# Reassignment of the PSUM banks between the row transposes and the second-layernorm transposes, with a new order of the router work on TensorE and ScalarE

A Trainium2 kernel in raw Bass, reviewed for correctness before it was run.

## The reference

~~~python
import numpy as np
import jax
import jax.numpy as jnp
def _softmax(x, axis=-1):
    return jax.nn.softmax(x, axis=axis)
def _gelu(x):
    return jax.nn.gelu(x, approximate=True)
def _silu(x):
    return jax.nn.silu(x)
def _sigmoid(x):
    return jax.nn.sigmoid(x)
def _layernorm(x, axis=-1, eps=1e-05):
    m = jnp.mean(x, axis=axis, keepdims=True)
    v = jnp.var(x, axis=axis, keepdims=True)
    return (x - m) / jnp.sqrt(v + eps)
def _scatter_add(tgt, idx, src, axis=0):
    return tgt.at[idx].add(src)
def _segment_sum(src, seg, n):
    return jax.ops.segment_sum(src, seg, n)
kernel_name = 'mk_xattn_ffn_d1_seqx_r4_9dc47b'
def setup_inputs(seed: int=0):
    np.random.seed(seed)
    _w = jnp.asarray
    def _rec_inputs():
        import jax
        import jax.numpy as jnp
        _rk = jax.random.key(seed)
        x = -0.000125 + 0.9999 * jax.random.normal(jax.random.fold_in(_rk, 1), (4, 512, 512), jnp.float32)
        _lenS = 512 - jax.random.randint(jax.random.fold_in(_rk, 7), (4,), 0, max(1, 512 // 4) + 1, jnp.int32)
        _lenS2 = 512 - jax.random.randint(jax.random.fold_in(_rk, 8), (4,), 0, max(1, 512 // 4) + 1, jnp.int32)
        _ctx_2048P = jax.random.normal(jax.random.fold_in(_rk, 11), (4, 16, 512), jnp.float32)
        _ctx_2048c = jax.random.dirichlet(jax.random.fold_in(_rk, 511), 0.3 * jnp.ones((16,), jnp.float32), (4, 512))
        _ctx_2048t = jnp.einsum('bsk,bkd->bsd', _ctx_2048c, _ctx_2048P)
        _ctx_2048t = _ctx_2048t * jax.lax.rsqrt(jnp.mean(jnp.square(_ctx_2048t)) + 1e-12) * 0.953939
        ctx_2048 = -0.000514642 + 1.00011 * (_ctx_2048t + 0.3 * jax.random.normal(jax.random.fold_in(_rk, 611), (4, 512, 512), jnp.float32))
        _validS = jnp.arange(512)[None, :] < _lenS[:, None]
        _validS2 = jnp.arange(512)[None, :] < _lenS2[:, None]
        _causal = jnp.tril(jnp.ones((512, 512), dtype=bool))
        mask_BxS2_bk0 = jnp.logical_not(jnp.broadcast_to(_validS2[:, :], (4, 512)))
        return (x, ctx_2048, mask_BxS2_bk0)
    x, ctx_2048, mask_BxS2_bk0 = _rec_inputs()
    def _L0_xattn_setup():
        import jax, jax.numpy as jnp
        import numpy as np
        key = jax.random.key(seed)
        k1, k2, k3 = jax.random.split(key, 3)
        B, S, D, M = (8, 512, 512, 128)
        hidden_states = jax.random.normal(k1, (B, S, D), dtype=jnp.float32)
        memory_tokens = jax.random.normal(k2, (B, M, D), dtype=jnp.float32)
        memory_mask = jax.random.randint(k3, (B, M), 0, 2).astype(jnp.bool_)
        return {'hidden_states': hidden_states, 'memory_tokens': memory_tokens, 'memory_mask': memory_mask}
    _L0_xattn_all = _L0_xattn_setup()
    _L0_xattn_in = {k: v for k, v in _L0_xattn_all.items() if k in ()}
    del _L0_xattn_all
    def _L0_ffn_setup():
        import jax, jax.numpy as jnp
        import numpy as np
        NUM_EXPERTS = 8
        TOP_K = 2
        key = jax.random.key(seed)
        ks = jax.random.split(key, 5)
        B, L, D, H = (2, 512, 512, 1024)
        return {'layer_input': jax.random.normal(ks[0], (B, L, D), jnp.float32), 'router_weight': jax.random.normal(ks[1], (NUM_EXPERTS, D), jnp.float32) * 0.02, 'w_in': jax.random.normal(ks[2], (NUM_EXPERTS, 2 * H, D), jnp.float32) * 0.02, 'w_out': jax.random.normal(ks[3], (NUM_EXPERTS, D, H), jnp.float32) * 0.02, 'bias': jax.random.normal(ks[4], (D,), jnp.float32) * 0.02}
    _L0_ffn_all = _L0_ffn_setup()
    _L0_ffn_in = {k: v for k, v in _L0_ffn_all.items() if k in ('router_weight', 'w_in', 'w_out', 'bias')}
    del _L0_ffn_all
    return {'x': x, 'ctx_2048': ctx_2048, 'mask_BxS2_bk0': mask_BxS2_bk0, 'L0_ffn_router_weight': _L0_ffn_in['router_weight'], 'L0_ffn_w_in': _L0_ffn_in['w_in'], 'L0_ffn_w_out': _L0_ffn_in['w_out'], 'L0_ffn_bias': _L0_ffn_in['bias']}
def reference(x, ctx_2048, mask_BxS2_bk0, L0_ffn_router_weight, L0_ffn_w_in, L0_ffn_w_out, L0_ffn_bias):
    import jax
    import jax.numpy as jnp
    def _L0_xattn_ref(hidden_states, memory_tokens, memory_mask):
        import jax, jax.numpy as jnp
        import numpy as np
        B, S, D = hidden_states.shape
        scale = 1.0 / jnp.sqrt(jnp.asarray(D, hidden_states.dtype))
        scores = jnp.einsum('bsd,bmd->bsm', hidden_states, memory_tokens) * scale
        neg_inf = jnp.asarray(-1e+30, scores.dtype)
        scores = jnp.where(memory_mask[:, None, :], scores, neg_inf)
        attn = jax.nn.softmax(scores, axis=-1)
        readout = jnp.einsum('bsm,bmd->bsd', attn, memory_tokens)
        valid_b = jnp.any(memory_mask, axis=-1)
        out = jnp.where(valid_b[:, None, None], readout, jnp.zeros_like(readout))
        return out
    def _L0_ffn_ref(layer_input, router_weight, w_in, w_out, bias):
        import jax, jax.numpy as jnp
        import numpy as np
        NUM_EXPERTS = 8
        TOP_K = 2
        B, L, D = layer_input.shape
        x = layer_input.reshape(-1, D)
        T = x.shape[0]
        logits = (x @ router_weight.T).astype(jnp.float32)
        top_vals, top_idx = jax.lax.top_k(logits, TOP_K)
        top_gates = jax.nn.softmax(top_vals, axis=1).astype(x.dtype)
        dense_gates = jnp.zeros((T, NUM_EXPERTS), x.dtype)
        dense_gates = dense_gates.at[jnp.arange(T)[:, None], top_idx].set(top_gates)
        def expert_step(acc, ew):
            wi, wo, g = ew
            h = x @ wi.T
            a, b = jnp.split(h, 2, axis=-1)
            o = jax.nn.silu(a) * b @ wo.T
            return (acc + g[:, None] * o, None)
        acc, _ = jax.lax.scan(expert_step, jnp.zeros_like(x), (w_in, w_out, dense_gates.T))
        return acc.reshape(B, L, D) + bias
    x = x + _L0_xattn_ref(_layernorm(x, axis=-1), ctx_2048, mask_BxS2_bk0)
    x = x + _L0_ffn_ref(_layernorm(x, axis=-1), L0_ffn_router_weight, L0_ffn_w_in, L0_ffn_w_out, L0_ffn_bias)
    return x
_drawn_inputs = setup_inputs
def setup_inputs(seed=0):
    import zlib
    import numpy as np
    out = dict(_drawn_inputs(seed))
    spreads = {}
    factors = {'L0_ffn_bias': 3.397}
    for name, (base, spread) in spreads.items():
        noise = np.random.default_rng([zlib.crc32(name.encode()), seed]).standard_normal(out[name].shape)
        drawn = base * np.exp(spread * noise) if base else spread * noise
        out[name] = jnp.asarray(drawn.astype(out[name].dtype))
    for name, factor in factors.items():
        out[name] = (out[name] * factor).astype(out[name].dtype)
    return out
~~~

## The kernel before

This version passed the check below.

Parts that the change does not touch are left out, as marked.

~~~python
from contextlib import ExitStack
import concourse.bass as bass
from concourse import mybir
P = 128
F32 = mybir.dt.float32
F32R = mybir.dt.float32r
F16 = mybir.dt.float16
I32 = mybir.dt.int32
ALU = mybir.AluOpType
ACT = mybir.ActivationFunctionType
AX = mybir.AxisListType.X
TOP_K = 2
HI, LO = 0, 1
PASSES = ((HI, HI), (HI, LO), (LO, HI))
CHUNKS = 4
LN_EPS = 1e-5
NEG = -1e30
LOWEST = -3.0e38
def xattn_moe_kernel(nc, x, ctx_rows, ctx_cols, mask, router_cols, w_in, w_out, bias, out):
    T, D = x.shape
    B, M, _ = ctx_rows.shape
    E = router_cols.shape[1]
    KD = D // P
    KM = M // P
    TT = T // P
    TB = TT // B
    WI = w_in.shape[3]
    WO = w_out.shape[3]
    CF = WI // KD
    CG = CF // 2
    KS = CG // P
    SLOT_TILES = (TOP_K * T - E) // P + E
    SLOTS_T = SLOT_TILES + 2 + SLOT_TILES % 2
    SCALE = float(D) ** -0.5
    assert T % P == 0 and D == 512 and M == 512 and KS == 2 and TB == 4 and WO == KS * D and B % 2 == 0
    xn_dram = nc.dram_tensor("xn_rows", (T, D), F32, kind="Internal").ap()
    with ExitStack() as ctx:
        def sb(name, shape, dt=F32):
            return ctx.enter_context(nc.sbuf_tensor(name, shape, dt))
        def sem(name):
            return ctx.enter_context(nc.semaphore(name))
# ... lines 42 to 44 left out
        win = sb("win", [P, 2, CHUNKS, WI], F32R)
        wout = sb("wout", [P, 2, CHUNKS, WO], F32R)
        raw_in = sb("raw_in", [P, CHUNKS, WI])
        raw_out = sb("raw_out", [P, CHUNKS, WO])
        rows = sb("rows", [P, 2, D])
        rowsT = [sb(f"rowsT{i}", [P, 2, KD, P], F32R) for i in range(2)]
        work = sb("work", [P, 2, D])
        probs = sb("probs", [P, 2, D])
# ... lines 53 to 55 left out
        earlier = sb("earlier", [P, P])
        router = sb("router", [P, KD, E])
        mvs = sb("mvs", [P, 2 * TB, 2])
        rstd = sb("rstd", [P, 2 * TB])
# ... lines 60 to 73 left out
        in_use = sb("in_use", [1, 1], I32)
        sink_act, sink_dve, sink_pool = (sb(f"sink_{e}", [P, 2 * CHUNKS]) for e in ("act", "dve", "pool"))
        gate_in, gate_out = sb("gate_in", [P, TT]), sb("gate_out", [P, TT])
        slots, lanes, tiles = (sb(n, [P, TOP_K, TT]) for n in ("slots", "lanes", "tiles"))
# ... lines 78 to 86 left out
        CTXW = 2 * 2 * KD * M
        def ctx_part(par, kind, part, k):
            off = kind * 2 * KD * M + part * KD * M + k * M
            return win_flat[:, bass.ds(par * CTXW + off, M)]
        probsT = [wout_flat[:, i * 2 * M:(i + 1) * 2 * M].rearrange("p (h k q) -> p h k q", h=2, k=KM)
                  for i in range(2)]
        MASK_AT = 4 * M
# ... lines 94 to 98 left out
        CT = TOP_K * TT
        lane_hot = hot[:, 0:CT * P].rearrange("p (q l) -> p q l", l=P)
        tile_hot = hot[:, CT * P:CT * (P + 3 * SLOTS_T)].rearrange("p (q i l) -> p q i l", i=3, l=SLOTS_T)
        tables = work[:].rearrange("p h d -> p (h d)").rearrange("p (i e t) -> p i e t", e=E, t=TT)
        (logits_et, both_et, before_et, upto_et, top1_et, top2_et, eq_et, _) = (tables[:, i, :, :] for i in range(8))
        tile_is = work[:].rearrange("p h d -> p (h d)")[:, 0:TT * SLOTS_T].rearrange("p (t l) -> p t l", l=SLOTS_T)
        small = rows[:, 1, 0:P]
        small_plan = rows[:, 1, P:P + E * SLOTS_T]
        plan_f = probs[0:1, 1, 0:7 * SLOTS_T].rearrange("p (i t) -> p i t", i=7)
        ctx_raw = [raw_in[:, 2, :].rearrange("p (k m) -> p k m", k=KD),
                   raw_in[:, 3, :].rearrange("p (k m) -> p k m", k=KD)]
        rows2 = raw_out[:, 0, :].rearrange("p (j d) -> p j d", j=2)
        rows2T = raw_out[:, 1, :].rearrange("p (j k q) -> p j k q", j=2, k=KD)
        mask_i = raw_out[:, 2, 0:M].bitcast(I32)
        bias_bc = raw_out[:, 3, M:2 * M]
        bank = [ctx.enter_context(nc.psum_tensor(f"bank{i}", [P, 512], F32)) for i in range(8)]
        b_rowsT = bank[0:2]
        b_scores = bank[2:4]
        b_probsT, b_rows2T, b_read, b_logits = bank[4:8]
        b_rows2T_tail = [b_rows2T, b_probsT]
        b_h = bank[0:4]
        b_gT = bank[4:6]
        b_xT, b_y = bank[6:8]
        x_in, x_next, x_rest, ctxT_in, ctxR_in, mask_in, router_in, bias_in = (sem(n) for n in (
            "x_in", "x_next", "x_rest", "ctxT_in", "ctxR_in", "mask_in", "router_in", "bias_in"))
        consts = sem("consts")
        stats, rs_in, rs_sqrt, rs_step, rstd_ready = (sem(n) for n in ("stats", "rs_in", "rs_sqrt", "rs_step", "rstd_ready"))
        rows_ready, rowsT_done, rowsT_hi, rowsT_lo = (sem(n) for n in ("rows_ready", "rowsT_done", "rowsT_hi", "rowsT_lo"))
        ctx_hi, ctx_ready = sems("ctx_hi", 2), sems("ctx_ready", 2)
        mask_done = sem("mask_done")
        scores_done, maxed, negmax, exp_done = (sem(n) for n in ("scores_done", "maxed", "negmax", "exp_done"))
        probsT_done, probsT_hi, probsT_lo, read_done = (sem(n) for n in ("probsT_done", "probsT_hi", "probsT_lo", "read_done"))
        norm_step, resid_done, mv2_done = sem("norm_step"), sem("resid_done"), sem("mv2_done")
        xn_stored = sems("xn_stored", 2)
        rows2_ready, rows2T_done, rows2T_copied, logits_done, biased, out_based = (
            sem(n) for n in ("rows2_ready", "rows2T_done", "rows2T_copied", "logits_done", "biased", "out_based"))
        route, gate_exp, chosen, counts_done, onehots, token_sum, tokens_ready, plan_ready = (
            sem(n) for n in ("route", "gate_exp", "chosen", "counts_done", "onehots", "token_sum", "tokens_ready", "plan_ready"))
        raw_sem = sems("raw", CHUNKS)
        win_hi, win_ready, wout_hi, wout_ready = (sems(n, CHUNKS) for n in ("win_hi", "win_ready", "wout_hi", "wout_ready"))
        idx_ready, gathered, xT_done, xT_hi, xT_ready = (sem(n) for n in ("idx_ready", "gathered", "xT_done", "xT_hi", "xT_ready"))
        h_ready, silu_done, g_done, gT_done, gT_hi, gT_ready = (
# ... lines 141 to 150 left out
        block = ctx.enter_context(nc.Block())
        def ctx_pieces(b, j, last=False):
            if j == 0:
                return [(1, b, k) for k in range(KM // 2, KM)]
            if last:
                return []
            if j < 3:
                return [(0, b + 1, k) for k in range((j - 1) * (KD // 2), j * (KD // 2))]
            return [(1, b + 1, k) for k in range(KM // 2)]
        @block.sync
        def _(sp):
            def load_ctx(kind, b):
                src = (ctx_cols, ctx_rows)[kind]
                sp.dma_start(ctx_raw[kind], src[bass.ds(b, 1), :, :].rearrange("o (k p) m -> p (o k) m", p=P)).then_inc(
                    (ctxT_in, ctxR_in)[kind], 16)
            def load_mask(b):
# ... lines 167 to 171 left out
            def store_rows(b):
                for j in range(TB):
                    n = TB * b + j
                    sp.wait_ge(rows2_ready, n + 1)
                    sp.sem_inc(order, 1)
                    sp.dma_start(at(xn_tiles, n), rows2[:, j % 2, :]).then_inc(xn_stored[j % 2], 16)
            for p in range(2):
                sp.sem_inc(xn_stored[p], 16)
# ... lines 180 to 185 left out
            sp.dma_start(bias_bc, bias.to_broadcast((P, D))).then_inc(bias_in, 16)
            def batch(b, first=False, last=False):
                if not last:
                    sp.wait_ge(ctx_ready[0], KD * b + KD)
                    sp.sem_inc(order, 1)
                    load_ctx(0, b + 1)
# ... lines 192 to 201 left out
                else:
                    sp.wait_ge(ctx_ready[0], KD * B)
                    load_win(2, 0)
                    sp.wait_ge(ctx_ready[1], KM * B)
# ... lines 206 to 250 left out
        def _(pool):
# ... lines 252 to 263 left out
            for dst, pattern, base, per_partition in (
                    (lane_ids, [[1, P]], 0, 0), (falling, [[-1, E]], E, 0), (tile_starts, [[P, TT]], 0, 0),
                    (token_ids, [[P, TT]], 1, 1), (spare_row, [[0, 1]], T + 1, 1)):
                pool.iota(dst[:], pattern=pattern, base=base, channel_multiplier=per_partition,
                          allow_small_or_imprecise_dtypes=True).then_inc(consts, 1)
            def ctx_lo(kind, b, k):
                pool.wait_ge(ctx_hi[kind], KD * b + k + 1)
                pool.sem_inc(order, 1)
                pool.tensor_tensor(ctx_part(b % 2, kind, LO, k), ctx_raw[kind][:, k, :],
                                   ctx_part(b % 2, kind, HI, k), ALU.subtract).then_inc(ctx_ready[kind], 1)
            def add_bias(b, j):
                n = TB * b + j
# ... lines 276 to 278 left out
            def base_out(b):
# ... lines 280 to 283 left out
                pool.dma_start(out_tiles[:, bass.ds(TB * b, TB), :], resid[:, bass.ds(TB * b, TB), :]).then_inc(out_based, 16)
            def batch(b, first=False, last=False):
                for j in range(TB):
                    for piece in ctx_pieces(b, j, last):
# ... lines 288 to 311 left out
            def gather(t):
                pool.wait_ge(idx_ready, t + 1)
                pool.sem_inc(order, 1)
                pool.indirect_dma_start(rows[:, 0, :], None, xn_dram,
                                        bass.IndirectOffsetOnAxis(idx[:], 0)).then_inc(gathered, 16)
            for c in range(CHUNKS):
                pool.wait_ge(wout_hi[c], 1)
                lo_of(c).then_inc(wout_ready[c], 1)
# ... lines 320 to 331 left out
            changed = pool.snap(pool.value_load(plan[0:1, 1, 0:1], min_val=0, max_val=1))
            for c in range(CHUNKS - 1):
                wout_lo(c, 1, changed)
            def tile(t):
                this_changed = pool.snap(pool.value_load(plan[0:1, 1, bass.ds(t, 1)], min_val=0, max_val=1))
                next_changed = pool.snap(pool.value_load(plan[0:1, 1, bass.ds(t + 1, 1)], min_val=0, max_val=1))
                wout_lo(CHUNKS - 1, t + 1, this_changed)
                pool.wait_ge(gathered, 16 * t + 32)
                pool.tensor_copy(idx[:], col(token_of, t + 2)).then_inc(idx_ready, 1)
                pool.wait_ge(xT_done, t + 2)
                gather(t + 2)
                for c in range(CHUNKS - 1):
                    wout_lo(c, t + 2, next_changed)
                pool.wait_ge(y_added, 16 * t + 16)
# ... lines 346 to 358 left out
        def _(pe):
            pe.sem_inc(rowsT_done, 2)
            pe.sem_inc(scores_done, 2)
            pe.sem_inc(probsT_done, 2)
            pe.sem_inc(read_done, 2)
            pe.sem_inc(rows2T_done, 2)
            pe.sem_inc(logits_done, 2)
            pe.sem_inc(gT_done, 2)
            pe.sem_inc(y_part, 2)
            pe.wait_ge(consts, 7)
            def transposes(dst, src, n):
                for k in range(n):
                    mm = pe.transpose(dst[:, k * P:(k + 1) * P], src[:, k * P:(k + 1) * P], ident[:])
                return mm
            def rows_turn(n, j):
                pe.wait_ge(rows_ready, n + 1)
                pe.wait_ge(rowsT_lo, n + 1)
                transposes(b_rowsT[j % 2], rows[:, j % 2, :], KD).then_inc(rowsT_done, 1)
            def scores(n, b, j):
                par = b % 2
                pe.wait_ge(ctx_ready[0], KD * b + KD)
                pe.wait_ge(mask_done, 2 * b + 2)
                pe.wait_ge(rowsT_lo, n + 3)
                pe.wait_ge(exp_done, n + 1)
                pe.matmul(b_scores[j % 2][:], ones_r, mask_neg[:, bass.ds(par * M, M)], start=True, stop=False)
                m = 0
                for k in range(KD):
                    for s, v in PASSES:
                        m += 1
                        mm = pe.matmul(b_scores[j % 2][:], rowsT[j % 2][:, s, k, :], ctx_part(par, 0, v, k),
                                       start=False, stop=(m == 3 * KD))
                mm.then_inc(scores_done, 1)
            def probs_turn(n, j):
                pe.wait_ge(exp_done, n + 3)
                pe.wait_ge(probsT_lo, n + 1)
                transposes(b_probsT, probs[:, j % 2, :], KM).then_inc(probsT_done, 1)
            def read(n, b, j):
                par = b % 2
                pe.wait_ge(ctx_ready[1], KM * b + KM)
                pe.wait_ge(probsT_lo, n + 2)
                pe.wait_ge(resid_done, n + 2)
                m = 0
                for k in range(KM):
                    for s, v in PASSES:
                        mm = pe.matmul(b_read[:], probsT[j % 2][:, s, k, :], ctx_part(par, 1, v, k),
                                       start=(m == 0), stop=(m == 3 * KM - 1))
                        m += 1
                mm.then_inc(read_done, 1)
            def rows2_turn(b, j, tail=False):
                n = TB * b + j
                pe.wait_ge(rows2_ready, n + 1)
                if tail and j:
                    pe.wait_ge(rows2T_copied, n)
                else:
                    pe.wait_ge(rows2T_copied, n + 1)
                transposes(b_rows2T_tail[j % 2] if tail else b_rows2T, rows2[:, j % 2, :], KD).then_inc(rows2T_done, 1)
            def logits(b, j):
                n = TB * b + j
                pe.wait_ge(rows2T_copied, n + 2)
                for k in range(KD):
                    mm = pe.matmul(b_logits[:, bass.ds(n * E, E)], rows2T[:, j % 2, k, :], router[:, k, :],
                                   start=(k == 0), stop=(k == KD - 1))
                mm.then_inc(logits_done, 1)
            def slot(b, j, first=False, last=False):
                n = TB * b + j
                second = not first and j == 3
                if not (last and j == TB - 1):
                    rows_turn(n + 1, j + 1)
                if second:
                    logits(b - 1, 0)
                    rows2_turn(b - 1, 1)
                scores(n, b, j)
                if second:
                    logits(b - 1, 1)
                    rows2_turn(b - 1, 2)
                if not (first and j == 0):
                    probs_turn(n - 1, j - 1)
                if not (first and j < 2):
                    read(n - 2, b - 1 if j < 2 else b, j - 2)
                if not first and j == 2:
                    rows2_turn(b - 1, 0)
                if second:
                    logits(b - 1, 2)
                    rows2_turn(b - 1, 3)
                    logits(b - 1, 3)
            rows_turn(0, 0)
            for j in range(TB):
                slot(0, j, first=True)
            pe.wait_ge(router_in, 16)
            with pe.Fori(1, B - 1) as b:
                for j in range(TB):
                    slot(b, j)
            for j in range(TB):
                slot(B - 1, j, last=True)
            probs_turn(TT - 1, TB - 1)
            read(TT - 2, B - 1, TB - 2)
            read(TT - 1, B - 1, TB - 1)
            rows2_turn(B - 1, 0, tail=True)
            for j in range(TB):
                if j + 1 < TB:
                    rows2_turn(B - 1, j + 1, tail=True)
                logits(B - 1, j)
            pe.wait_ge(chosen, 1)
            pe.matmul(bank[0][:, 0:TT * E], earlier[:], both_et, start=True, stop=False)
            pe.matmul(bank[0][:, 0:TT * E], ones[:], before_et, start=False, stop=True)
            pe.matmul(bank[1][:, 0:E], ones[:], upto_et[:, :, TT - 1], start=True, stop=True).then_inc(counts_done, 1)
            for q in range(CT):
                if q % TT == 0:
                    pe.wait_ge(onehots, 2 * (q // TT) + 2)
                mm = pe.matmul(bank[2][:, 0:3 * SLOTS_T], lane_hot[:, q, :], tile_hot[:, q, :, :].rearrange("p i l -> p (i l)"),
                               start=(q == 0), stop=(q == CT - 1))
            mm.then_inc(token_sum, 1)
            def x_turn(t):
                pe.wait_ge(gathered, 16 * t + 16)
                pe.wait_ge(xT_ready, t + 1)
                transposes(b_xT, rows[:, 0, :], KD).then_inc(xT_done, 1)
            def up(t, c):
                if c == 0:
# ... lines 477 to 479 left out
                m = 0
                for k in range(KD):
                    for s, v in PASSES:
                        mm = pe.matmul(b_h[c][:], rowsT[0][:, s, k, :], win[:, v, c, k * CF:(k + 1) * CF],
                                       start=(m == 0), stop=(m == 3 * KD - 1))
                        m += 1
                mm.then_inc(h_ready, 1)
# ... lines 487 to 490 left out
            def down(t, c):
# ... lines 492 to 496 left out
                for k in range(KS):
                    for s, v in PASSES:
                        mm = pe.matmul(b_y[:], gT[c % 2][:, s, k, :], wout[:, v, c, k * D:(k + 1) * D],
                                       start=(c == 0 and m == 0), stop=(c == CHUNKS - 1 and m == 3 * KS - 1))
                        m += 1
                mm.then_inc(y_part, 1)
# ... lines 503 to 511 left out
                x_turn(t + 1)
                down(t, 2)
                g_turn(t, 3)
                up(t + 1, 0)
                down(t, 3)
            x_turn(0)
            up(0, 0)
            pe.wait_ge(plan_ready, 1)
            with pe.Fori(0, SLOT_TILES) as t:
                live = pe.snap(pe.value_load(plan[0:1, 3, bass.ds(t, 1)], min_val=0, max_val=1))
                with pe.If(live != 0):
                    tile(t)
        @block.scalar
        def _(act):
            act.sem_inc(exp_done, 2)
            act.sem_inc(rows2T_copied, 1)
            def root(r, cols):
                act.wait_ge(rs_in, r + 1)
                act.activation(ve[:, 1, cols], ve[:, 0, cols], ACT.Sqrt).then_inc(rs_sqrt, 1)
            def ctx_hi_of(kind, b, k):
                act.wait_ge((ctxT_in, ctxR_in)[kind], 16 * b + 16)
                act.activation(ctx_part(b % 2, kind, HI, k), ctx_raw[kind][:, k, :], ACT.Copy).then_inc(ctx_hi[kind], 1)
            def split_ctx(b, j, first, last):
                for kind, of, k in ctx_pieces(b, j, last):
                    if kind == 0:
                        act.wait_ge(scores_done, TB * b + 2)
                    elif j >= 2:
                        act.wait_ge(read_done, TB * b + 2)
                    elif not first:
                        act.wait_ge(read_done, TB * b - TB + 2)
                    ctx_hi_of(kind, of, k)
            def rows_hi(n, j):
                act.wait_ge(rowsT_done, n + 3)
                act.wait_ge(scores_done, n + 1)
                act.activation(rowsT[j % 2][:, HI, :, :].rearrange("p k q -> p (k q)"), b_rowsT[j % 2][:], ACT.Copy).then_inc(rowsT_hi, 1)
            def exps(n, j):
                act.wait_ge(negmax, n + 1)
                act.wait_ge(probsT_done, n + 1)
                act.activation(probs[:, j % 2, :], b_scores[j % 2][:], ACT.Exp, bias=smax[:, j, 1:2], scale=SCALE,
                               accum_out=smax[:, j, 2:3]).then_inc(exp_done, 1)
            def probs_hi(n, j):
                act.wait_ge(probsT_done, n + 3)
                act.wait_ge(read_done, n + 1)
                act.activation(probsT[j % 2][:, HI, :, :].rearrange("p k q -> p (k q)"), b_probsT[:], ACT.Copy).then_inc(probsT_hi, 1)
            def normalise2(b, j):
                n = TB * b + j
                act.wait_ge(rstd_ready, 2 * b + 6)
                act.wait_ge(rows2T_done, n + 1)
                act.wait_ge(xn_stored[j % 2], 32 * b + 16 * (j // 2) + 16)
                act.activation(rows2[:, j % 2, :], at(resid, n), ACT.Identity, bias=shift2[:, j:j + 1],
                               scale=rstd[:, j:j + 1]).then_inc(rows2_ready, 1)
            def rows2_copy(b, j, tail=False):
                n = TB * b + j
                act.wait_ge(rows2T_done, n + 3)
                act.wait_ge(logits_done, n + 1)
                src = b_rows2T_tail[j % 2] if tail else b_rows2T
                act.activation(rows2T[:, j % 2, :, :].rearrange("p k q -> p (k q)"), src[:], ACT.Copy).then_inc(rows2T_copied, 1)
            def slot(b, j, first=False, last=False):
                n = TB * b + j
                second = not first and j == 3
                if second:
                    rows2_copy(b - 1, 0)
                if not (last and j == TB - 1):
                    rows_hi(n + 1, j + 1)
                if j == 2:
                    root(b + 1, slice(TB, 2 * TB) if first else slice(0, TB) if last else slice(0, 2 * TB))
                if second:
                    rows2_copy(b - 1, 1)
                    normalise2(b - 1, 2)
                elif not (first and j == 0):
                    probs_hi(n - 1, j - 1)
                exps(n, j)
                if not first and j == 2:
                    normalise2(b - 1, 0)
                    normalise2(b - 1, 1)
                if second:
                    rows2_copy(b - 1, 2)
                    normalise2(b - 1, 3)
                    probs_hi(n - 1, j - 1)
                split_ctx(b, j, first, last)
                if second:
                    rows2_copy(b - 1, 3)
            def hi_of(kind, c):
                dst, raw = ((win, raw_in), (wout, raw_out))[kind]
                return act.activation(dst[:, HI, c, :], raw[:, c, :], ACT.Copy)
            def first_win_hi(c):
                act.wait_ge(raw_sem[c], 16)
                hi_of(0, c).then_inc(win_hi[c], 1)
            root(0, slice(TB, 2 * TB))
            for k in range(KD):
                ctx_hi_of(0, 0, k)
            for k in range(KM // 2):
                ctx_hi_of(1, 0, k)
            rows_hi(0, 0)
            for j in range(TB):
                slot(0, j, first=True)
            with act.Fori(1, B - 1) as b:
                for j in range(TB):
                    slot(b, j)
            for j in range(TB):
                slot(B - 1, j, last=True)
                if j >= 2:
                    act.wait_ge(read_done, TT - TB + 2)
                    first_win_hi(j - 2)
            probs_hi(TT - 1, TB - 1)
            first_win_hi(2)
            first_win_hi(3)
            root(B + 1, slice(0, TB))
            normalise2(B - 1, 0)
            normalise2(B - 1, 1)
            for j in range(TB):
                rows2_copy(B - 1, j, tail=True)
                if j + 2 < TB:
                    normalise2(B - 1, j + 2)
            act.wait_ge(gate_exp, 1)
            act.activation(gate_out[:], gate_in[:], ACT.Exp).then_inc(gate_exp, 1)
            def split(kind, c, r, flag, used=None):
                done = (win_hi, wout_hi)[kind][c]
                with act.If(flag != 0):
                    if used is not None:
                        act.wait_ge(*used)
                    act.wait_ge(raw_sem[c], 32 * r + 32)
                    hi_of(kind, c).then_inc(done, 1)
                with act.Else():
                    act.wait_ge(done, r)
                    act.copy(sink_act[:, kind * CHUNKS + c:kind * CHUNKS + c + 1], ones[:, 0:1]).then_inc(done, 1)
            def win_split(c, t, flag):
                split(0, c, t + 1, flag, (h_ready, 4 * t + c - 3))
            def wout_split(c, t, flag):
                split(1, c, t + 1, flag, (y_part, 4 * t + c - 1))
            def x_hi(t):
                act.wait_ge(xT_done, t + 1)
                act.activation(rowsT[0][:, HI, :, :].rearrange("p k q -> p (k q)"), b_xT[:], ACT.Copy).then_inc(xT_hi, 1)
            def silu(t, c):
                act.wait_ge(h_ready, 4 * t + c + 1)
                act.wait_ge(g_done, 4 * t + c + 3)
                act.activation(silus[c % 2], b_h[c][:, 0:CG], ACT.Silu).then_inc(silu_done, 1)
            def g_hi(t, c):
                act.wait_ge(gT_done, 4 * t + c + 3)
                act.wait_ge(y_part, 4 * t + c + 1)
                act.activation(gT[c % 2][:, HI, :, :].rearrange("p k q -> p (k q)"), b_gT[c % 2][:, 0:CG], ACT.Copy).then_inc(gT_hi, 1)
            def tile(t):
                silu(t, 1)
# ... lines 655 to 660 left out
                this_changed = act.snap(act.value_load(plan[0:1, 1, bass.ds(t, 1)], min_val=0, max_val=1))
                wout_split(CHUNKS - 1, t, this_changed)
                silu(t, 3)
                g_hi(t, 2)
# ... lines 665 to 673 left out
            act.wait_ge(token_sum, 1)
            for c in range(CHUNKS):
                act.wait_ge(raw_sem[c], 32)
                hi_of(1, c).then_inc(wout_hi[c], 1)
# ... lines 678 to 683 left out
            silu(0, 0)
            for c in range(CHUNKS - 1):
                split(1, c, 1, changed)
            with act.Fori(0, SLOT_TILES) as t:
# ... lines 688 to 691 left out
        def _(dve):
            dve.sem_inc(rowsT_lo, 2)
            dve.sem_inc(probsT_lo, 1)
            dve.sem_inc(resid_done, 2)
# ... lines 696 to 699 left out
            FIRST, SECOND, BOTH = slice(TB, 2 * TB), slice(0, TB), slice(0, 2 * TB)
            def stats1(b, js):
# ... lines 702 to 704 left out
                dve.wait_ge(stats, 2 * TB * b + 2 * js[0] + 2)
                if not (isinstance(b, int) and b == 0):
                    dve.wait_ge(rows_ready, TB * b - TB + js[-1] + 1)
                dve.sem_inc(order, 1)
                for j in js:
                    dve.bn_aggr(mvs[:, TB + j, :], bn1[:, j, :]).then_inc(stats, 1)
            def root_in(r, cols):
                dve.tensor_scalar(ve[:, 0, cols], mvs[:, cols, 1], LN_EPS, None, ALU.add).then_inc(rs_in, 1)
            def root_out(r, cols, second):
                n = cols
                dve.wait_ge(rs_sqrt, r + 1)
# ... lines 716 to 723 left out
                dve.tensor_tensor(rstd[:, n], ve[:, 2, n], ve[:, 3, n], ALU.mult).then_inc(rstd_ready, 1)
                dve.wait_ge(rstd_ready, 2 * r + 1)
                if second:
                    dve.scalar_tensor_tensor(out=shift2[:], in0=mvs[:, 0:TB, 0], scalar=-1.0, in1=rstd[:, 0:TB],
                                             op0=ALU.mult, op1=ALU.mult).then_inc(rstd_ready, 1)
                    dve.wait_ge(rstd_ready, 2 * r + 2)
                else:
                    dve.sem_inc(rstd_ready, 1)
            def normalise(n, j):
                dve.wait_ge(rowsT_done, n + 1)
                dve.tensor_scalar(rows[:, j % 2, :], at(resid, n), mvs[:, TB + j, 0:1],
                                  rstd[:, TB + j:TB + j + 1], ALU.subtract, ALU.mult).then_inc(rows_ready, 1)
            def rows_lo(n, j):
                dve.wait_ge(rowsT_hi, n + 1)
                hl = rowsT[j % 2]
                dve.tensor_tensor(hl[:, LO, :, :].rearrange("p k q -> p (k q)"), b_rowsT[j % 2][:],
                                  hl[:, HI, :, :].rearrange("p k q -> p (k q)"), ALU.subtract).then_inc(rowsT_lo, 1)
            def mask_row(b):
                dve.wait_ge(mask_in, 16 * b + 16)
                dve.tensor_scalar(mask_neg[0:1, bass.ds((b % 2) * M, M)], mask_i[0:1, :], -1.0, -NEG / SCALE,
                                  ALU.add, ALU.mult).then_inc(mask_done, 1)
                dve.tensor_reduce(valid[:, bass.ds(b, 1)], mask_i, AX, ALU.max).then_inc(mask_done, 1)
            def row_max(n, j):
                dve.wait_ge(scores_done, n + 3)
                dve.tensor_reduce(smax[:, j, 0:1], b_scores[j % 2][:], AX, ALU.max).then_inc(maxed, 1)
                dve.wait_ge(maxed, n + 1)
                dve.tensor_scalar(smax[:, j, 1:2], smax[:, j, 0:1], -SCALE, None, ALU.mult).then_inc(negmax, 1)
            def probs_lo(n, j):
                dve.wait_ge(probsT_hi, n + 1)
                dve.tensor_tensor(probsT[j % 2][:, LO, :, :].rearrange("p k q -> p (k q)"), b_probsT[:],
                                  probsT[j % 2][:, HI, :, :].rearrange("p k q -> p (k q)"), ALU.subtract).then_inc(probsT_lo, 1)
            def residual(n, b, j):
                dve.wait_ge(exp_done, n + 3)
# ... lines 757 to 759 left out
                dve.wait_ge(norm_step, 3 * n + 2)
                dve.wait_ge(read_done, n + 3)
                dve.scalar_tensor_tensor(out=at(resid, n), in0=b_read[:], scalar=smax[:, j, 4:5], in1=at(resid, n),
                                         op0=ALU.mult, op1=ALU.add).then_inc(resid_done, 1)
                dve.wait_ge(resid_done, n + 3)
# ... lines 765 to 768 left out
                dve.bn_aggr(mvs[:, j, :], bn2[:, j, :]).then_inc(mv2_done, 1)
            def slot(b, j, first=False, last=False):
                n = TB * b + j
                if not (last and j == TB - 1):
                    rows_lo(n + 1, j + 1)
                if j == 2:
                    root_out(b + 1, FIRST if first else SECOND if last else BOTH, not first)
                if not (last and j >= 2):
                    normalise(n + 2, (j + 2) % TB)
                if not last and j == 1:
                    stats1(b + 1, (2, 3))
                row_max(n, j)
                if not (first and j == 0):
                    probs_lo(n - 1, (j - 1) % TB)
                if not (first and j < 2):
                    residual(n - 2, b - 1 if j < 2 else b, (j - 2) % TB)
                if not last and j == 0:
                    dve.wait_ge(x_next if first else x_rest, 16)
                    dve.sem_inc(order, 1)
                    stats1(b + 1, (0, 1))
                if j == 1:
                    if not last:
                        dve.wait_ge(stats, 2 * TB * b + 4 * TB)
                    if not first:
                        dve.wait_ge(mv2_done, TB * b)
                    root_in(b + 1, FIRST if first else SECOND if last else BOTH)
                if j == 3 and not last:
                    mask_row(b + 1)
            dve.wait_ge(consts, 3)
# ... lines 798 to 802 left out
            mask_row(0)
            root_out(0, FIRST, False)
            normalise(0, 0)
            normalise(1, 1)
            for k in range(KD // 2):
                dve.wait_ge(ctx_hi[0], k + 1)
                dve.tensor_tensor(ctx_part(0, 0, LO, k), ctx_raw[0][:, k, :], ctx_part(0, 0, HI, k), ALU.subtract).then_inc(ctx_ready[0], 1)
            rows_lo(0, 0)
            for j in range(TB):
# ... lines 812 to 823 left out
            for c in range(CHUNKS):
                dve.wait_ge(win_hi[c], 1)
                dve.tensor_tensor(win[:, LO, c, :], raw_in[:, c, :], win[:, HI, c, :], ALU.subtract).then_inc(win_ready[c], 1)
            steps = [0]
            def step(ins):
# ... lines 829 to 920 left out
            def win_lo(c, r, flag):
                with dve.If(flag != 0):
                    dve.wait_ge(win_hi[c], r + 1)
                    dve.tensor_tensor(win[:, LO, c, :], raw_in[:, c, :], win[:, HI, c, :], ALU.subtract).then_inc(win_ready[c], 1)
                with dve.Else():
                    dve.wait_ge(win_hi[c], r + 1)
                    dve.wait_ge(win_ready[c], r)
                    dve.tensor_copy(sink_dve[:, c:c + 1], ones[:, 0:1]).then_inc(win_ready[c], 1)
            def x_lo(t):
                dve.wait_ge(xT_hi, t + 1)
                dve.tensor_tensor(rowsT[0][:, LO, :, :].rearrange("p k q -> p (k q)"), b_xT[:],
                                  rowsT[0][:, HI, :, :].rearrange("p k q -> p (k q)"), ALU.subtract).then_inc(xT_ready, 1)
            def product(t, c):
                dve.wait_ge(silu_done, 4 * t + c + 1)
                dve.wait_ge(gT_done, 4 * t + c + 1)
                dve.tensor_tensor(gated[c % 2], b_h[c][:, CG:CF], silus[c % 2], ALU.mult).then_inc(g_done, 1)
            def g_lo(t, c):
                dve.wait_ge(gT_hi, 4 * t + c + 1)
                dve.tensor_tensor(gT[c % 2][:, LO, :, :].rearrange("p k q -> p (k q)"), b_gT[c % 2][:, 0:CG],
                                  gT[c % 2][:, HI, :, :].rearrange("p k q -> p (k q)"), ALU.subtract).then_inc(gT_ready, 1)
            def y_out(t):
                dve.wait_ge(y_part, 4 * t + CHUNKS + 2)
                dve.wait_ge(y_added, 16 * t + 16)
                dve.sem_inc(order, 1)
# ... lines 945 to 969 left out
def kernel(x, ctx_2048, mask_BxS2_bk0, L0_ffn_router_weight, L0_ffn_w_in, L0_ffn_w_out, L0_ffn_bias):
# ... lines 971 to 973 left out
    B, S, D = x.shape
    E, H = L0_ffn_w_out.shape[0], L0_ffn_w_out.shape[2]
    CG = H // CHUNKS
# ... lines 977 to 990 left out
    aps = [nc.dram_tensor(name, a.shape, mybir.dt.from_np(a.dtype), kind="ExternalInput").ap()
           for name, a in arrays.items()]
    out = nc.dram_tensor("out", (B * S + P, D), F32, kind="ExternalOutput").ap()
# ... lines 994 to 997 left out
~~~

## The change

The attention phase gives the first-layernorm transposes a single PSUM bank and spends the freed bank on double-buffering the second-layernorm transposes, both in the batch loop and in the tail. With two banks for those transposes, the tail no longer needs its own variant. In each batch's last slot, the transposes, copies and router matmuls of the previous batch are spread around scores, probabilities and read so that TensorE waits less on ScalarE. The first split of the expert input weights moves out of the last batch's slots to just after the attention phase.

~~~diff
--- before.py
+++ after.py
@@ -111,12 +111,11 @@
         rows2T = raw_out[:, 1, :].rearrange("p (j k q) -> p j k q", j=2, k=KD)
         mask_i = raw_out[:, 2, 0:M].bitcast(I32)
         bias_bc = raw_out[:, 3, M:2 * M]
         bank = [ctx.enter_context(nc.psum_tensor(f"bank{i}", [P, 512], F32)) for i in range(8)]
-        b_rowsT = bank[0:2]
+        b_rowsT, b_probsT, b_read, b_logits = bank[0], bank[4], bank[6], bank[7]
         b_scores = bank[2:4]
-        b_probsT, b_rows2T, b_read, b_logits = bank[4:8]
-        b_rows2T_tail = [b_rows2T, b_probsT]
+        b_rows2T = [bank[1], bank[5]]
         b_h = bank[0:4]
         b_gT = bank[4:6]
         b_xT, b_y = bank[6:8]
         x_in, x_next, x_rest, ctxT_in, ctxR_in, mask_in, router_in, bias_in = (sem(n) for n in (
@@ -371,10 +370,10 @@
                     mm = pe.transpose(dst[:, k * P:(k + 1) * P], src[:, k * P:(k + 1) * P], ident[:])
                 return mm
             def rows_turn(n, j):
                 pe.wait_ge(rows_ready, n + 1)
-                pe.wait_ge(rowsT_lo, n + 1)
-                transposes(b_rowsT[j % 2], rows[:, j % 2, :], KD).then_inc(rowsT_done, 1)
+                pe.wait_ge(rowsT_lo, n + 2)
+                transposes(b_rowsT, rows[:, j % 2, :], KD).then_inc(rowsT_done, 1)
             def scores(n, b, j):
                 par = b % 2
                 pe.wait_ge(ctx_ready[0], KD * b + KD)
                 pe.wait_ge(mask_done, 2 * b + 2)
@@ -403,19 +402,16 @@
                         mm = pe.matmul(b_read[:], probsT[j % 2][:, s, k, :], ctx_part(par, 1, v, k),
                                        start=(m == 0), stop=(m == 3 * KM - 1))
                         m += 1
                 mm.then_inc(read_done, 1)
-            def rows2_turn(b, j, tail=False):
+            def rows2_turn(b, j):
                 n = TB * b + j
                 pe.wait_ge(rows2_ready, n + 1)
-                if tail and j:
-                    pe.wait_ge(rows2T_copied, n)
-                else:
-                    pe.wait_ge(rows2T_copied, n + 1)
-                transposes(b_rows2T_tail[j % 2] if tail else b_rows2T, rows2[:, j % 2, :], KD).then_inc(rows2T_done, 1)
+                pe.wait_ge(rows2T_copied, n + 1)
+                transposes(b_rows2T[j % 2], rows2[:, j % 2, :], KD).then_inc(rows2T_done, 1)
             def logits(b, j):
                 n = TB * b + j
-                pe.wait_ge(rows2T_copied, n + 2)
+                pe.wait_ge(rows2T_copied, n + 3)
                 for k in range(KD):
                     mm = pe.matmul(b_logits[:, bass.ds(n * E, E)], rows2T[:, j % 2, k, :], router[:, k, :],
                                    start=(k == 0), stop=(k == KD - 1))
                 mm.then_inc(logits_done, 1)
@@ -423,24 +419,22 @@
                 n = TB * b + j
                 second = not first and j == 3
                 if not (last and j == TB - 1):
                     rows_turn(n + 1, j + 1)
-                if second:
-                    logits(b - 1, 0)
-                    rows2_turn(b - 1, 1)
                 scores(n, b, j)
                 if second:
-                    logits(b - 1, 1)
-                    rows2_turn(b - 1, 2)
+                    rows2_turn(b - 1, 0)
+                    rows2_turn(b - 1, 1)
                 if not (first and j == 0):
                     probs_turn(n - 1, j - 1)
                 if not (first and j < 2):
                     read(n - 2, b - 1 if j < 2 else b, j - 2)
-                if not first and j == 2:
-                    rows2_turn(b - 1, 0)
                 if second:
+                    logits(b - 1, 0)
+                    rows2_turn(b - 1, 2)
+                    logits(b - 1, 1)
+                    rows2_turn(b - 1, 3)
                     logits(b - 1, 2)
-                    rows2_turn(b - 1, 3)
                     logits(b - 1, 3)
             rows_turn(0, 0)
             for j in range(TB):
                 slot(0, j, first=True)
@@ -452,12 +446,12 @@
                 slot(B - 1, j, last=True)
             probs_turn(TT - 1, TB - 1)
             read(TT - 2, B - 1, TB - 2)
             read(TT - 1, B - 1, TB - 1)
-            rows2_turn(B - 1, 0, tail=True)
+            rows2_turn(B - 1, 0)
             for j in range(TB):
                 if j + 1 < TB:
-                    rows2_turn(B - 1, j + 1, tail=True)
+                    rows2_turn(B - 1, j + 1)
                 logits(B - 1, j)
             pe.wait_ge(chosen, 1)
             pe.matmul(bank[0][:, 0:TT * E], earlier[:], both_et, start=True, stop=False)
             pe.matmul(bank[0][:, 0:TT * E], ones[:], before_et, start=False, stop=True)
@@ -523,9 +517,9 @@
                     tile(t)
         @block.scalar
         def _(act):
             act.sem_inc(exp_done, 2)
-            act.sem_inc(rows2T_copied, 1)
+            act.sem_inc(rows2T_copied, 2)
             def root(r, cols):
                 act.wait_ge(rs_in, r + 1)
                 act.activation(ve[:, 1, cols], ve[:, 0, cols], ACT.Sqrt).then_inc(rs_sqrt, 1)
             def ctx_hi_of(kind, b, k):
@@ -542,9 +536,9 @@
                     ctx_hi_of(kind, of, k)
             def rows_hi(n, j):
                 act.wait_ge(rowsT_done, n + 3)
                 act.wait_ge(scores_done, n + 1)
-                act.activation(rowsT[j % 2][:, HI, :, :].rearrange("p k q -> p (k q)"), b_rowsT[j % 2][:], ACT.Copy).then_inc(rowsT_hi, 1)
+                act.activation(rowsT[j % 2][:, HI, :, :].rearrange("p k q -> p (k q)"), b_rowsT[:], ACT.Copy).then_inc(rowsT_hi, 1)
             def exps(n, j):
                 act.wait_ge(negmax, n + 1)
                 act.wait_ge(probsT_done, n + 1)
                 act.activation(probs[:, j % 2, :], b_scores[j % 2][:], ACT.Exp, bias=smax[:, j, 1:2], scale=SCALE,
@@ -559,38 +553,36 @@
                 act.wait_ge(rows2T_done, n + 1)
                 act.wait_ge(xn_stored[j % 2], 32 * b + 16 * (j // 2) + 16)
                 act.activation(rows2[:, j % 2, :], at(resid, n), ACT.Identity, bias=shift2[:, j:j + 1],
                                scale=rstd[:, j:j + 1]).then_inc(rows2_ready, 1)
-            def rows2_copy(b, j, tail=False):
+            def rows2_copy(b, j):
                 n = TB * b + j
                 act.wait_ge(rows2T_done, n + 3)
                 act.wait_ge(logits_done, n + 1)
-                src = b_rows2T_tail[j % 2] if tail else b_rows2T
-                act.activation(rows2T[:, j % 2, :, :].rearrange("p k q -> p (k q)"), src[:], ACT.Copy).then_inc(rows2T_copied, 1)
+                act.activation(rows2T[:, j % 2, :, :].rearrange("p k q -> p (k q)"), b_rows2T[j % 2][:], ACT.Copy).then_inc(rows2T_copied, 1)
             def slot(b, j, first=False, last=False):
                 n = TB * b + j
                 second = not first and j == 3
-                if second:
-                    rows2_copy(b - 1, 0)
                 if not (last and j == TB - 1):
                     rows_hi(n + 1, j + 1)
                 if j == 2:
                     root(b + 1, slice(TB, 2 * TB) if first else slice(0, TB) if last else slice(0, 2 * TB))
                 if second:
-                    rows2_copy(b - 1, 1)
-                    normalise2(b - 1, 2)
+                    rows2_copy(b - 1, 0)
                 elif not (first and j == 0):
                     probs_hi(n - 1, j - 1)
                 exps(n, j)
                 if not first and j == 2:
                     normalise2(b - 1, 0)
                     normalise2(b - 1, 1)
                 if second:
-                    rows2_copy(b - 1, 2)
+                    rows2_copy(b - 1, 1)
+                    probs_hi(n - 1, j - 1)
+                    normalise2(b - 1, 2)
                     normalise2(b - 1, 3)
-                    probs_hi(n - 1, j - 1)
                 split_ctx(b, j, first, last)
                 if second:
+                    rows2_copy(b - 1, 2)
                     rows2_copy(b - 1, 3)
             def hi_of(kind, c):
                 dst, raw = ((win, raw_in), (wout, raw_out))[kind]
                 return act.activation(dst[:, HI, c, :], raw[:, c, :], ACT.Copy)
@@ -609,19 +601,17 @@
                 for j in range(TB):
                     slot(b, j)
             for j in range(TB):
                 slot(B - 1, j, last=True)
-                if j >= 2:
-                    act.wait_ge(read_done, TT - TB + 2)
-                    first_win_hi(j - 2)
             probs_hi(TT - 1, TB - 1)
-            first_win_hi(2)
-            first_win_hi(3)
+            act.wait_ge(read_done, TT - TB + 2)
+            for c in range(CHUNKS):
+                first_win_hi(c)
             root(B + 1, slice(0, TB))
             normalise2(B - 1, 0)
             normalise2(B - 1, 1)
             for j in range(TB):
-                rows2_copy(B - 1, j, tail=True)
+                rows2_copy(B - 1, j)
                 if j + 2 < TB:
                     normalise2(B - 1, j + 2)
             act.wait_ge(gate_exp, 1)
             act.activation(gate_out[:], gate_in[:], ACT.Exp).then_inc(gate_exp, 1)
@@ -735,9 +725,9 @@
                                   rstd[:, TB + j:TB + j + 1], ALU.subtract, ALU.mult).then_inc(rows_ready, 1)
             def rows_lo(n, j):
                 dve.wait_ge(rowsT_hi, n + 1)
                 hl = rowsT[j % 2]
-                dve.tensor_tensor(hl[:, LO, :, :].rearrange("p k q -> p (k q)"), b_rowsT[j % 2][:],
+                dve.tensor_tensor(hl[:, LO, :, :].rearrange("p k q -> p (k q)"), b_rowsT[:],
                                   hl[:, HI, :, :].rearrange("p k q -> p (k q)"), ALU.subtract).then_inc(rowsT_lo, 1)
             def mask_row(b):
                 dve.wait_ge(mask_in, 16 * b + 16)
                 dve.tensor_scalar(mask_neg[0:1, bass.ds((b % 2) * M, M)], mask_i[0:1, :], -1.0, -NEG / SCALE,
~~~

## The check

The check is the build for the chip, then a run in the instruction-level simulator with its race detector on. The run must end, and the outputs must be finite and agree with the reference within bounds. The ways it can end:

A. it passes
B. a data race: two accesses to the same memory (SBUF, PSUM or DRAM) that nothing orders, a PSUM bank conflict among them
C. a semaphore race: a wait that different increments can meet, or an increment or clear that is not ordered with a wait and can change what the wait sees
D. deadlock or hang: instructions wait on each other for ever, whether the build finds the cycle, the simulator stops, or the run times out
E. NaN or inf turns up in an output or on the way
F. wrong values: finite, but they differ from the reference by more than the check allows
G. a read of memory that was never written or still holds another tile's data, or an access out of bounds
H. the build refuses the kernel: no space, an operand or instruction that the hardware rules do not allow, or a check of the builder such as low-precision accumulation
I. the chip stops the program with an error

## The review, before the run

Sizes: B=4, TB=4, TT=16. Below, n is a global row tile and m is a row tile of the previous batch.

**Bank 0, now the only `b_rowsT`.** TensorE writes it, then ScalarE (`rows_hi`) and VectorE (`rows_lo`) read it. `rowsT_lo` starts at 2, so `pe.wait_ge(rowsT_lo, n + 2)` needs n completed lows, which are tiles 0..n-1. The previous tile is therefore fully read before the overwrite. `rows_lo(n-1)` itself waits for `rowsT_hi`, so ScalarE's read is covered too. Tile 0 passes on the initial 2, and tile 1 needs `rows_lo(0)`, which the VectorE prologue issues. The SBUF copies `rowsT[j % 2]` keep two buffers, guarded by `scores_done, n + 1`.

**Banks 1 and 5, `b_rows2T[j % 2]`.** ScalarE now primes `rows2T_copied` with 2. `wait_ge(rows2T_copied, n + 1)` in `rows2_turn` then means copies 0..m-2 are done, which covers the last reader of the same bank. The parity of j equals that of m because TB is even. Logits wait for `n + 3`, which is copy m itself. Every visible wait on this semaphore moved with the new initial value. ScalarE is the only incrementer, in program order.

**SBUF `rows2T` and `rows2`.** Copy m waits for `logits_done, n + 1`, which means logits m-2. `normalise2` waits for `rows2T_done, n + 1`, which means turn m-2, and for the store on `xn_stored[j % 2]`. Both are unchanged and still correct.

**Deadlock, slot j=3.** This place deserves the least trust.
- TensorE order: rows_turn(n+1), scores(n), turn 0, turn 1, probs_turn(n-1), read(n-2), logits 0, turn 2, logits 1, turn 3, logits 2, logits 3.
- ScalarE order: rows_hi(n+1), copy 0, exps(n), copy 1, probs_hi(n-1), normalise2 2 and 3, split_ctx, copy 2, copy 3.
- Turns 0 and 1 need `normalise2` 0 and 1, issued in slot j=2. Copy 0 needs only turn 0.
- exps(n) needs row_max(n) on VectorE, which sits behind `rows_lo(n+1)`. That needs rows_hi(n+1), the first ScalarE step.
- probs_turn(n-1) needs exps(n-1) and probs_lo(n-2), both from the previous slot.
- normalise2 2 and 3 need turns 0 and 1, already issued. Turn 2 needs copy 0 and normalise2 2. Copy 2 needs logits 0, which TensorE issues before turn 2. Turn 3 and copy 3 follow the same pattern.
- Both `normalise2` calls still precede `split_ctx`, so `store_rows` or an `add_bias` waiting on `rows2_ready` cannot hold back the context pieces.

No cycle appears.

**Tail.** Turn 12 needs 13 on `rows2T_copied`, turn 13 needs 14, and logits 12 needs 15 (copy 12). Turn 14 also needs 15, plus `normalise2(B-1, 2)`, which ScalarE issues right after copy 12. Logits 15 need 18, which is 2+16, so the totals close. The old tail's use of bank 4 is gone, so bank 4 belongs only to the probabilities here.

**First weight split.** `first_win_hi` writes `win[:, HI]`, elements 0..8191, which is context parity 0 (batch 2). `read_done, TT - TB + 2` = 14 covers reads 0..11, and `probs_hi(TT-1)` has already waited for 16. Batch 3 reads the other half. All four splits still precede `root(B + 1, ...)`, so VectorE's wait on `win_hi` closes.

**Later bank reuse.** The routing matmuls into banks 0 to 2 follow `pe.wait_ge(chosen, 1)`. TensorE has by then also seen all 16 copies through logits 15, which covers banks 1 and 5. `b_h` and `b_gT` come later still.

**Accumulation.** The Trainium skill's PSUM page says a `first_mm` matmul clears the written bits of its whole bank in the quadrants it writes. Logits groups share bank 7, but each group's four matmuls are contiguous, so no open group loses its bits.

**Shapes and numerics.** Operands keep their shapes and dtypes, and the arithmetic is unchanged. The remaining doubt is the omitted bodies of `add_bias` and the SP tail. A wait there on the old `rows2T_copied` count would be one too weak, but nothing shown points to one.

Chances: A 91%, B 3%, C 1%, D 3%, E 0.3%, F 1%, G 0.3%, H 0.3%, I 0.1%.

Forecast: A

## The result

The version passed the check.

## Which parts matter

Each of these was run through the same check:

- the change without its part at lines 115 to 376 (from `b_rowsT = bank[0:2]`) of the kernel before: was refused by the build ("IndexError: too many indices for AP: access pattern is 1-dimensional, but 2 were indexed /   line 445, in _: slot(b, j) /   line 426, in slot: rows2_turn(b - 1, 0)")

## Why

The map changes less than it looks. `b_probsT`, `b_read` and `b_logits` keep banks 4, 6 and 7. What moves is bank 1, from the first-layernorm transposes to the second ones, which now alternate between banks 1 and 5. Two buffer counts changed, and the waits had to follow.

**Bank 0: two buffers became one.** The guard is `pe.wait_ge(rowsT_lo, n + 2)` with `dve.sem_inc(rowsT_lo, 2)`, so tile n waits for the lows of tiles 0 to n-1. `rows_lo` waits for `rowsT_hi`, so ScalarE's read of the bank is covered as well. Keeping the old `n + 1` would have left a gap at tile 1: its wait is for 2, the initial value, and `normalise(1, 1)` stands in VectorE's prologue before `rows_lo(0, 0)`. TensorE could then have written tile 1 over tile 0 with nothing ordering it after the readers. That slip was not run.

**Banks 1 and 5: one buffer became two.** For row tile m, with `act.sem_inc(rows2T_copied, 2)`:
- `pe.wait_ge(rows2T_copied, n + 1)` in `rows2_turn` means m-1 copies, tiles 0 to m-2. Tile m-2 is the last user of the same bank.
- `pe.wait_ge(rows2T_copied, n + 3)` in `logits` means m+1 copies, copy m included.

Had the logits wait stayed at `n + 2`, it could have passed before copy m, for example at logits 0, leaving the read of `rows2T` unordered with its write. Had the initial value stayed 1, `n + 3` would ask for copy m+1. In the first trip of the batch loop, TensorE would stop at the logits of tile 3, which stand before the turn of tile 4 in its own order. ScalarE's copy 4 waits for that turn, so neither would move. Neither slip was run.

**The new order in slot j = 3.** On TensorE, turns 0 and 1 follow `scores` and precede `probs_turn`. On ScalarE, copy 0 comes before `exps` and copy 1 before `probs_hi`. Within the slot, copy 0 waits only for turn 0, whose row came from `normalise2` in slot 2. `exps(n, j)` needs `scores` through VectorE, and `scores` stands earlier on TensorE. Turn 2 needs copy 0 and the third `normalise2`, which itself needs turn 0 and the store of that turn's row. Copy 2 needs logits 0, placed before turn 2. Copy 3 needs logits 1, placed before turn 3. Each of these waits points to earlier work.

**The tail.** Turn 14 waits for 15, which is 2 plus copies 0 to 12. ScalarE does copy 12 and then `normalise2` for tile 14. Logits 15 wait for 18, which is 2 + 16. After that TensorE may reuse bank 1 for the counts matmul, since every copy out of it is done.

**Weights over the context.** `first_win_hi` writes elements 0 to 8191 of `win`, which is context parity 0. Before it, `probs_hi(TT - 1, TB - 1)` waits for `read_done` 16, so reads 0 to 13 are done, and those include every read of batch 2. The explicit `act.wait_ge(read_done, TT - TB + 2)` is already met there.

**What the runs settle.** The whole change passed. Without the part at lines 115 to 376, the build stopped with "IndexError: too many indices for AP: access pattern is 1-dimensional, but 2 were indexed". There `b_rows2T` is still one bank, and `b_rows2T[j % 2]` indexes into it. That shows only that the parts depend on the new list. It does not test the wait values, the new order in slot 3 or the moved weight split. Several bodies that touch these rows, such as `add_bias`, are not printed. No timing is shown.

## On a chip

The skill's PSUM page says the chip raises an error when two engines touch one bank and quadrant at the same time. For banks 0, 1 and 5 in the attention phase, the waits quoted above, with the readers' waits on `rowsT_done` and `rows2T_done`, keep TensorE apart from ScalarE and VectorE in the code printed, but the readers of the logits in bank 7 are not printed. Nothing shown says whether the new order is faster on a chip.

## The review in hindsight

The forecast was right. Two steps decided it: turning each wait into a number of finished tiles ("copies 0..m-2 are done, which covers the last reader of the same bank"), and listing TensorE's and ScalarE's orders in slot j=3 side by side.

One sentence is inaccurate: "Every visible wait on this semaphore moved with the new initial value." The wait in `rows2_turn` kept its number, `n + 1`, outside the old tail. Raising the initial value from 1 to 2 loosened it from all m earlier copies to all but the last, and that is what the second bank permits. Outside the old tail, only the logits wait moved, from `n + 2` to `n + 3`, because its meaning had to stay the same. The review had worked out the correct meaning just before, so the conclusion was unaffected.

Its account of the weight split was sound: it noticed that `probs_hi(TT-1)` had already waited for 16, which makes the explicit wait redundant.

## What to carry to other kernels

When the number of buffers behind a semaphore changes, sort its waits into two kinds. A wait for a free buffer should change in meaning by as many tiles as there are buffers gained or lost, and a wait for data should keep its meaning, so its number must follow the initial value. Work out the first tiles separately, because there the initial value alone may satisfy the wait. When a handle becomes a list, every use must change with it; here the build refused a version in which the uses of `b_rows2T` had changed and the handle had not.
